# A change to a kernel

A Trainium2 kernel in raw Bass. Each change is traced through the code before it is run; then its result is given, and at the end why.

## The inputs

The reference program's inputs, by name, type and shape:

~~~text
L0_attn_x: float32 [4, 1024, 256]
L0_attn_Wq: float32 [256, 256]
L0_attn_bq: float32 [256]
L0_attn_Wk: float32 [256, 256]
L0_attn_bk: float32 [256]
L0_attn_Wv: float32 [256, 256]
L0_attn_bv: float32 [256]
L0_attn_Wo: float32 [256, 256]
L0_attn_bo: float32 [256]
L0_ffn_w_gate: float32 [8, 256]
L0_ffn_W1: float32 [8, 256, 1024]
L0_ffn_b1: float32 [8, 1024]
L0_ffn_W2: float32 [8, 1024, 256]
L0_ffn_b2: float32 [8, 256]
L1_attn_h_filter: float32 [4, 256]
L1_attn_g_filter: float32 [4, 256]
L1_attn_h_synth: float32 [4, 256]
L1_attn_g_synth: float32 [4, 256]
L1_attn_norm_gamma: float32 [256]
L1_attn_norm_beta: float32 [256]
L1_ffn_gate_w: float32 [8, 256]
L1_ffn_w1: float32 [8, 256, 256]
L1_ffn_b1: float32 [8, 256]
L1_ffn_w2: float32 [8, 256, 256]
L1_ffn_b2: float32 [8, 256]
~~~

## The kernel

This version passes the check below. Parts that the changes do not touch are left out, as marked.

~~~python
from contextlib import ExitStack
import concourse.bass as bass
from concourse import mybir
FP32 = mybir.dt.float32
BF16 = mybir.dt.bfloat16
I32 = mybir.dt.int32
ALU = mybir.AluOpType
ACT = mybir.ActivationFunctionType
AX = mybir.AxisListType
P = 128
B, S, D = 4, 1024, 256
N = B * S
H, HD = 16, 16
KC = D // P
NT = N // P
TB = S // P
E = 8
NH = B * H
L1, L2 = S // 2, S // 4
HALF = 512
SCALE = float(HD) ** -0.5
PARTS = 3
STACK = 6 * HD
# ... lines 24 to 29 stand in the diff
        self.nc, self.stack, self.sems = nc, stack, []
    def clear(self):
        for sem in self.sems:
            self.nc.gpsimd.sem_clear(sem)
    @staticmethod
    def label(name):
        n = Mem.uses[name] = Mem.uses.get(name, -1) + 1
        return f"{name}_{n}" if n else name
    def sb(self, name, shape, dt=FP32):
        return self.stack.enter_context(self.nc.sbuf_tensor(self.label(name), shape, dt))
    def ps(self, name, shape=(P, HALF), dt=FP32):
        return self.stack.enter_context(self.nc.psum_tensor(self.label(name), list(shape), dt))
    def sem(self, name):
        self.sems.append(self.stack.enter_context(self.nc.semaphore(self.label(name))))
        return self.sems[-1]
def wait_from(eng, sem, value):
    if not isinstance(value, int) or value > 0:
        eng.wait_ge(sem, value)
def wait_apart(eng, spare, sem, value):
    if not isinstance(value, int) or value > 0:
        eng.wait_ge(sem, value)
        eng.sem_inc(spare, 1)
def row_stats(nc, c, i):
    return nc.vector.bn_stats(c.six[:, bass.ds(i, 1), :].rearrange("p a d -> p (a d)"),
                       c.y[:, bass.ds(i, 1), :].rearrange("p a d -> p (a d)"))
def peeled(eng, count, body):
    body(0)
    with eng.Fori(1, count) as i:
        body(i)
def peeled_ends(eng, count, body):
    body(0, True, False)
    with eng.Fori(1, count - 1) as i:
        body(i, False, False)
    body(count - 1, False, True)
def stage_constants(nc, mem, c):
    c.ident = mem.sb("ident", [P, P])
    c.identb = mem.sb("identb", [P, P], BF16)
    zeroed, made = mem.sem("consts_zeroed"), mem.sem("consts_made")
    with nc.Block() as block:
        @block.gpsimd
        def _(pool):
            nc.gpsimd.memset(c.ident[:, :], 0.0).then_inc(zeroed, 1)
            nc.gpsimd.memset(c.identb[:, :], 0.0).then_inc(zeroed, 1)
            pool.wait_ge(zeroed, 2)
# ... lines 74 to 90 stand in the diff
        mem = Mem(nc, stack)
        w = mem.sb("w_qkv", [P, KC, 3 * D])
        bias = mem.sb("b_qk", [P, 2, KC])
# ... lines 94 to 96 left out
        part, stored = c.part, c.stored
        rest = [mem.sb(f"qk_rest{u}", [P, CH]) for u in range(2)]
        pq = [mem.ps(f"ps_qk{u}") for u in range(4)]
        pv = [mem.ps(f"ps_v{u}") for u in range(4)]
        loaded_w = mem.sem("a_weights")
        loaded_x = [mem.sem(f"a_x{h}") for h in range(2 * B)]
# ... lines 103 to 106 left out
        spare_p = mem.sem("a_spare")
        with nc.Block() as block:
            @block.sync
            def _(sp):
                sp.dma_start(w[:, :, :], a.wqkv.rearrange("(c p) n -> p c n", p=P)).then_inc(loaded_w, 16)
                sp.dma_start(bias[:, :, :], a.bqk).then_inc(loaded_w, 16)
                sp.dma_start(bv[:, :], a.bv.partition_broadcast(P)).then_inc(loaded_w, 16)
                def store(b):
                    for u in range(2):
                        for m in range(4):
                            sp.wait_ge(part3_ready, b * 8 + 4 * u + m + 1)
                            dst = (c.q_parts, c.k_parts)[m // 2]
                            sp.dma_start(
                                dst[b * H + (m % 2) * 8:b * H + (m % 2) * 8 + 8, :, :, u * CH:(u + 1) * CH]
                                .rearrange("h r s t -> (h r) s t"), part[m][:, :, :]).then_inc(stored[m], 16)
                for b in range(B):
                    store(b)
                    if b == 1:
# ... lines 125 to 131 stand in the diff
                def products(b):
                    for u in range(2):
                        pe.wait_ge(loaded_x[2 * b + u], 16)
# ... lines 135 to 168 left out
            def _(pool):
                def second(b):
                    for u in range(2):
                        for m in range(4):
                            wait_apart(pool, spare_p, rest_ready, b * 8 + 4 * u + m + 1)
                            nc.gpsimd.tensor_copy(part[m][:, 1, :], rest[m % 2][:, :]).then_inc(part2_ready, 1)
                for b in range(B):
                    second(b)
            @block.vector
            def _(dve):
# ... lines 179 to 187 left out
                def split(b):
                    for u in range(2):
# ... lines 190 to 195 left out
                        for t in range(4):
                            dve.wait_ge(v_ready, b * 8 + 4 * u + t + 1)
                            nc.vector.tensor_tensor(
                                c.v[:, b * H:(b + 1) * H, u * 4 + t, :],
                                pv[t][:, 0:D].rearrange("p (h r) -> p h r", h=H),
                                bv[:, :].rearrange("p (h r) -> p h r", h=H), ALU.add).then_inc(v_done, 1)
                dve.wait_ge(loaded_w, 48)
                for b in range(B):
                    split(b)
        mem.clear()
def stage_attention(nc, a, c):
    KT = TB
    with ExitStack() as stack:
        mem = Mem(nc, stack)
        qs, ks, slot_loaded = c.qs, c.ks, c.slot_loaded
# ... lines 211 to 222 stand in the diff
        LOADS, ROWS = 6 * 16, 7 * 16
        spare_p = mem.sem("b_spare")
        init = mem.sem("b_init")
        scores_ready, exp_done = mem.sem("b_scores"), mem.sem("b_exp")
        ring_ready, ring_used = mem.sem("b_ring_ready"), mem.sem("b_ring_used")
# ... lines 228 to 265 stand in the diff
            @block.sync
            def _(sp):
                for m in range(4):
                    sp.wait_ge(c.stored[m], 16 * 2 * B)
                def rows(u, at):
# ... lines 271 to 287 stand in the diff
                for j, v in enumerate(vpad):
                    pool.wait_ge(init, 2 * j + 1)
                    nc.gpsimd.memset(v[:, :, HD:HD + 1], 1.0).then_inc(init, 1)
                    pool.wait_ge(init, 2 * j + 2)
                    nc.gpsimd.memset(v[:, :, HD + 1:32], 0.0).then_inc(init, 1)
                pool.wait_ge(init, 5)
                def negate(n, u):
                    wait_apart(pool, spare_p, parts_done, n)
                    wait_apart(pool, spare_p, best_done, n + 1)
                    nc.gpsimd.tensor_scalar(neg[:, :], best[u % 2][:, :], -1.0, None, ALU.mult).then_inc(neg_order, 1)
                    wait_apart(pool, spare_p, neg_order, n * 2 + 1)
                    nc.gpsimd.tensor_copy(negp[u % 2][:, 0, :], neg[:, :]).then_inc(neg_order, 1)
                    wait_apart(pool, spare_p, neg_order, n * 2 + 2)
                    nc.gpsimd.tensor_tensor(negp[u % 2][:, 1, :], neg[:, :], negp[u % 2][:, 0, :],
                                            ALU.subtract).then_inc(parts_done, 1)
# ... lines 303 to 325 stand in the diff
                    nc.tensor.transpose(out[0:MAXROWS * KT, 0:P // 2].bitcast(BF16),
                                        negp[u % 2][:, :, :].rearrange("p s t -> p (s t)"),
                                        c.identb[:, :]).then_inc(ring_ready, 1)
                def pv(n, u, i):
                    pe.wait_ge(exp_done, n * KT + EDGES[i + 1])
                    if i == 0:
                        pe.wait_ge(v_copied, n + 1)
                        wait_from(pe, o_copied, n)
                    for kt in range(EDGES[i], EDGES[i + 1]):
                        probs = pt[:, kt, :].rearrange("p (b j q) -> p j b q", b=2, j=4)
                        for j in range(4):
# ... lines 337 to 350 stand in the diff
                        rows_unit(0, 0, at, ring[at % RING])
                        continue
                    if qt == 0 and half == 0:
# ... lines 354 to 362 stand in the diff
                            for j, (step, kind) in todo:
                                if step != kt or kind not in kinds:
                                    continue
# ... lines 366 to 388 stand in the diff
                            if kt == 1 and not (first and u == 0):
# ... lines 390 to 409 stand in the diff
                                wait_from(act, pv_done, (n - 1) * BURSTS + EDGES.index(kt) + 1)
# ... lines 411 to 427 stand in the diff
                    nc.vector.tensor_tensor(best[u % 2][:, :], unit_max[:, u % 2, 0, :], unit_max[:, u % 2, 1, :],
                                            ALU.max).then_inc(best_done, 1)
                def copy_rows(u, at, src):
# ... lines 431 to 447 stand in the diff
                        continue
                    reduce_unit(u, u, qt, half, at, ring[at % RING])
# ... lines 450 to 473 stand in the diff
        self.eng, self.sem, self.count = eng, sem, 0
    def __call__(self, instruction):
        instruction.then_inc(self.sem, 1)
        self.count += 1
        self.eng.wait_ge(self.sem, self.count)
def bcast(ap, shape):
    return ap.to_broadcast(shape)
def stage_output(nc, a, c, w2, w2_loaded):
# ... lines 482 to 586 stand in the diff
    with ExitStack() as stack:
        mem = Mem(nc, stack)
        loaded = [mem.sem(f"l_loaded{h}") for h in range(HALVES)]
        rows = src.rearrange("(i p) d -> p i d", p=P)
        with nc.Block() as block:
            @block.sync
            def _(sp):
                for h in range(HALVES):
                    sp.dma_start(c.y[:, h * HB:(h + 1) * HB, :], rows[:, h * HB:(h + 1) * HB, :])\
                        .then_inc(loaded[h], 16)
            @block.vector
            def _(dve):
                for h in range(HALVES):
                    dve.wait_ge(loaded[h], 16)
                    for i in range(h * HB, (h + 1) * HB):
                        row_stats(nc, c, i)
# ... lines 603 to 605 left out
        mem = Mem(nc, stack)
# ... lines 607 to 632 left out
            def _(act):
                act.wait_ge(var_ready, 1)
                nc.scalar.activation(root[:, :], var[:, :], ACT.Sqrt).then_inc(root_ready, 1)
# ... lines 636 to 639 left out
def stage_gate(nc, c, wgate, rows):
    HB, HALVES, BUFS, TURNS = TB // 2, 2 * B, 4, 6
    GROUPS, COLS = 4, TB * P // 4
    with ExitStack() as stack:
        mem = Mem(nc, stack)
# ... lines 645 to 648 left out
        p_tr = [mem.ps(f"g_ps_t{u}") for u in range(TURNS)]
        p_l, p_g = mem.ps("g_ps_logits_t"), mem.ps("g_ps_logits")
        loaded_w, cleared = mem.sem("g_weights"), mem.sem("g_cleared")
        ready, turned = mem.sem("g_ready"), mem.sem("g_turned")
# ... lines 653 to 655 left out
        stored = [mem.sem(f"g_stored{u}") for u in range(BUFS)]
# ... lines 657 to 661 left out
            def _(sp):
                sp.wait_ge(cleared, 1)
                sp.dma_start(wg[:, :, 0:E], wgate.rearrange("(c p) e -> p c e", p=P)).then_inc(loaded_w, 16)
                for h in range(HALVES):
                    sp.wait_ge(ready, h + 1)
                    sp.dma_start(halves[h], st[h % BUFS][:, :, :]).then_inc(stored[h % BUFS], 16)
                for u in range(BUFS):
                    sp.wait_ge(stored[u], 16 * (HALVES // BUFS))
            @block.gpsimd
            def _(pool):
                nc.gpsimd.memset(wg[:, :, :], 0.0).then_inc(cleared, 1)
# ... lines 673 to 766 left out
def stage_route(nc, c, tiles, fixed, rows, sums, late_loads=None, wide=1):
    with ExitStack() as stack:
        mem = Mem(nc, stack)
# ... lines 770 to 796 left out
        COLS = max(P, 2 * tiles)
# ... lines 798 to 801 left out
        made, shifted, ex_done = mem.sem("e_made"), mem.sem("e_shifted"), mem.sem("e_ex")
# ... lines 803 to 808 left out
            def _(sp):
                for b in range(B):
                    sp.dma_start(sums[b * S:(b + 1) * S, :], rows[b * S:(b + 1) * S, :]).then_inc(sums_copied, 16)
                sp.wait_ge(sums_copied, 16 * B)
# ... lines 813 to 830 left out
            def _(act):
                act.wait_ge(shifted, 1)
                nc.scalar.activation(t["ex"][:, :, :], t["ex"][:, :, :], ACT.Exp).then_inc(ex_done, 1)
                if late_loads is not None:
                    late_loads(act)
# ... lines 836 to 862 left out
                link(v.tensor_reduce(small["w2"][:, :], t["pr2"][:, :, :], axis=AX.X, op=ALU.max))
# ... lines 864 to 952 left out
def stage_experts_columns(nc, c, per, units, w1, w2, b2, func, rows, sums, finish=None):
    FC, T = D // P, per * P
# ... lines 955 to 957 left out
        mem = Mem(nc, stack)
# ... lines 959 to 964 left out
        p_y = [mem.ps(f"m_ps_y{n}") for n in range(2)]
# ... lines 966 to 1106 left out
def stage_experts_wide(nc, c, tiles, F, w1, w2, b2, func, rows, sums):
    FC, T = F // P, 2 * P
    BANKS = FC // 2
    with ExitStack() as stack:
        mem = Mem(nc, stack)
# ... lines 1112 to 1120 left out
        p_y = [mem.ps(f"m_ps_y{j}") for j in range(2)]
# ... lines 1122 to 1128 left out
        spare_p, spare_sp = mem.sem("m_spare"), mem.sem("m_spare_sp")
# ... lines 1130 to 1156 left out
                def add(t, u, n):
                    wait_apart(pool, spare_p, added[1 - u], n * 32 + u * 32)
                    for j in range(2):
                        wait_apart(pool, spare_p, idx_s, t * 2 + j + 1)
                        wait_apart(pool, spare_p, y_scaled, t * 2 + j + 1)
                        pool.indirect_dma_start(out=sums, out_offset=bass.IndirectOffsetOnAxis(ap=isc[u][j][:, :], axis=0),
                                                in_=ys[u][:, j, :], in_offset=None, bounds_check=N - 1,
                                                oob_is_err=False, compute_op=ALU.add).then_inc(added[u], 16)
# ... lines 1165 to 1257 left out
        mem = Mem(nc, stack)
        p_tr = [mem.ps(f"t_ps{u}") for u in range(4)]
        ready, turned, copied = mem.sem("t_ready"), mem.sem("t_turned"), mem.sem("t_copied")
        PAIRS = [(0, 2), (1, 3), (4, 6), (5, 7)]
        with nc.Block() as block:
            @block.vector
            def _(dve):
                nc.vector.memset(c.xe[:, :, :, L1:L1 + 2], 0.0)
                nc.vector.memset(c.xo[:, :, :, 0:1], 0.0)
                with dve.Fori(0, B) as b:
                    for t in range(TB):
                        normalised(nc, c, c.x2[:, bass.ds(b * TB + t, 1), :].rearrange("p a d -> p (a d)"),
                                   b * TB + t).then_inc(ready, 1)
# ... lines 1271 to 1295 left out
        mem = Mem(nc, stack)
# ... lines 1297 to 1307 left out
        qt = mem.sb("w_qt", [P, B, KC, 2, P])
# ... lines 1309 to 1311 left out
        den = mem.sb("w_den", [NH, L2])
        inv = [mem.sb(f"w_inv{u}", [P, KC, L2]) for u in range(2)]
        htt = mem.sb("w_ht", [P, B, KC, 2, P])
        banks = [mem.ps(f"w_ps{n}") for n in range(8)]
        loaded, order, made = mem.sem("w_loaded"), mem.sem("w_order"), mem.sem("w_made")
# ... lines 1317 to 1323 left out
        turned, qt_copied, ht_copied = mem.sem("w_turned"), mem.sem("w_qt_copied"), mem.sem("w_ht_copied")
# ... lines 1325 to 1335 left out
        HB = TB // 2
        PAIRS = TB // 2
# ... lines 1338 to 1343 left out
        def part(x, at, n, step=1):
            return lambda k: x[:, k, :, at:at + (n - 1) * step + 1:step]
        def of_batch(x, b, at, n, step=1):
# ... lines 1347 to 1349 left out
            def _(sp):
                sp.dma_start(fil[:, :, :, :], a.filters).then_inc(loaded, 16)
                sp.dma_start(gamma[:, :], a.gamma.partition_broadcast(P)).then_inc(affine_loaded, 16)
                sp.dma_start(beta[:, :], a.beta.partition_broadcast(P)).then_inc(affine_loaded, 16)
# ... lines 1354 to 1679 left out
    PARTS = 8
    EACH = NT // PARTS
    HALF = NT // 2
    def __init__(self, nc, c, mem, src, out):
        self.nc, self.c = nc, c
        self.src = src.rearrange("(i p) d -> p i d", p=P)
        self.out = out.rearrange("(i p) d -> p i d", p=P)
        self.rows = mem.sb("f_rows", [P, NT, D])
# ... lines 1688 to 1695 left out
        self.stored = mem.sem("f_stored")
# ... lines 1697 to 1715 left out
        for half in range(2):
# ... lines 1717 to 1747 left out
        for half in range(2):
# ... lines 1749 to 1759 left out
def build(nc, a, out):
    Mem.uses = {}
    c = Names()
    def dram(name, shape, dt=FP32):
        return nc.dram_tensor(name, shape, dt).ap()
    c.q_parts, c.k_parts = dram("q_parts", [NH, HD, PARTS, S], BF16), dram("k_parts", [NH, HD, PARTS, S], BF16)
    rows = [dram(f"rows{n}", [N, D]) for n in range(2)]
    sums = [dram(f"sums{n}", [N, D]) for n in range(2)]
    F0 = 4 * D
    WIDE = 2
    units = (N * 2 + E * (WIDE * P - 1)) // (WIDE * P)
# ... lines 1771 to 1774 left out
    with ExitStack() as stack:
        mem = Mem(nc, stack)
# ... lines 1777 to 1786 left out
        with ExitStack() as inner:
            m = Mem(nc, inner)
            w2 = m.sb("w2", [P, E * (F0 // P), D])
            late = m.sb("biases", [P, E * (F0 + D)])
            w2_loaded, b_loaded = m.sem("w2_loaded"), m.sem("b_loaded")
            flat = w2[:, :, :].rearrange("p f d -> p (f d)")
            half = E * (F0 // P) * D // 2
# ... lines 1794 to 1812 stand in the diff
            def late_loads(act):
                act.dma_start(b2, a.b2_0.partition_broadcast(P)).then_inc(b_loaded, 16)
                for e in range(E // 2, E):
                    act.dma_start(w2[:, e * FC:(e + 1) * FC, :], a.w2_0[e].rearrange("(f p) d -> p f d", p=P))\
                        .then_inc(w2_loaded, 16)
            stage_route(nc, c, most, None, rows[0], sums[0], late_loads, WIDE)
            with nc.Block() as block:
                @block.tensor
                def _(pe):
                    pe.wait_ge(w2_loaded, 16 * E)
                @block.vector
                def _(dve):
                    dve.wait_ge(b_loaded, 16)
            stage_experts_wide(nc, c, units, F0, a.w1_0, w2, b2, ACT.Gelu, rows[0], sums[0])
            m.clear()
        with ExitStack() as inner:
# ... lines 1829 to 1839 left out
            w2 = m.sb("w2_1", [P, E * KC, D])
# ... lines 1841 to 1850 left out
                def _(pe):
                    pe.wait_ge(loaded, 32)
                @block.vector
                def _(dve):
                    dve.wait_ge(loaded, 32)
# ... lines 1856 to 1893 left out
    rows = r.results[0]["out_rows"]
    return rows.reshape(B, J, 2, P, D).transpose(0, 1, 3, 2, 4).reshape(B, S, D)
~~~

## The check

Each version is built for the chip and then run in the instruction-level simulator with its race detector on. The run must end, and the outputs must be finite and agree with the reference within bounds. A version can fail by a data race, a semaphore race, a deadlock, NaN or inf, wrong values, a read of memory that it has not written, or a refusal by the build. The simulator fills memory that was never written with NaN and refuses most reads of bytes that still belong to an earlier tile. The race detector takes semaphore waits and drains, with what follows from them, as order. Queue order serves between TensorE's matmuls and transposes, except in the row-tile case below; on another engine it does not order a compute instruction's write after an earlier compute instruction's read, whatever the distance. It also counts as data races, when nothing orders them, two engines on one PSUM bank and 32-partition quadrant, reads included; two matmuls from different row tiles of one tiling mode into one bank and quadrant; and two Pool instructions in which different Q7 cores both read or both write the same 16 partitions, the cores being counted from each operand's start partition. A wait on an engine's compute instruction covers its earlier compute instructions. Most reads of SBUF or PSUM bytes last written under another tensor's name are refused, padding included.

## Change 1, to the kernel above

~~~diff
--- before.py
+++ after.py
@@ -24,6 +24,8 @@
 RING = 3
 MAXROWS = 2
 SLOTS = 4
+HEADS = 8
+BLOCKS = 8
 class Mem:
     uses = {}
     def __init__(self, nc, stack):
@@ -74,17 +76,31 @@
             for m in (c.ident, c.identb):
                 nc.gpsimd.affine_select(out=m[:, :], in_=m[:, :], compare_op=ALU.not_equal, fill=1.0, base=0,
                                         pattern=[[-1, P]], channel_multiplier=1).then_inc(made, 1)
-def load_slot(sp, c, g, u):
+def load_slot(sp, c, n, u):
     for dst, src, deep in ((c.qs, c.q_parts, True), (c.ks, c.k_parts, False)):
         at = 0
-        for n in (3, 2, 1):
+        for count in (3, 2, 1):
             if deep:
-                rows = src[bass.ds(g * SLOTS + u, 1), :, 0:n, :].rearrange("h r s t -> (h r) s t")
+                rows = src[bass.ds(n, 1), :, 0:count, :].rearrange("h r s t -> (h r) s t")
             else:
-                rows = src[bass.ds(g * SLOTS + u, 1), :, 3 - n:4 - n, :]
-                rows = rows.rearrange("h r s t -> (h r) s t").to_broadcast([HD, n, S])
-            sp.dma_start(dst[at:at + n * HD, u, :], rows).then_inc(c.slot_loaded[u], 16)
-            at += n * HD
+                rows = src[bass.ds(n, 1), :, 3 - count:4 - count, :]
+                rows = rows.rearrange("h r s t -> (h r) s t").to_broadcast([HD, count, S])
+            sp.dma_start(dst[at:at + count * HD, u, :], rows).then_inc(c.slot_loaded[u], 16)
+            at += count * HD
+def load_block(sp, c, g):
+    raw = c.o_raw[bass.ds(g * HEADS, HEADS), :, :]
+    sp.dma_start(c.raw[:, :, :].rearrange("p j f -> p (j f)"), raw[:, 0:HD, :]).then_inc(c.raw_loaded, 16)
+    sp.dma_start(c.den[:, :], raw[:, HD, :]).then_inc(c.den_loaded, 16)
+def store_reciprocals(sp, c, g):
+    sp.dma_start(c.o_inv[bass.ds(g, 1), :].rearrange("a (p f) -> (a p) f", p=P), c.rden[:, :]).then_inc(c.inv_stored, 16)
+def load_reciprocals(sp, c, g):
+    rows = c.o_inv[bass.ds(g, 1), :].rearrange("a (h f) -> (a h) f", h=HEADS).unsqueeze(1)
+    sp.dma_start(c.inv[:, :, :].rearrange("p j f -> p (j f)"), rows.to_broadcast([HEADS, HD, S])).then_inc(c.inv_loaded, 16)
+def scale_block(v, c, kb):
+    def split(x):
+        return x.rearrange("p j (b q) -> p j b q", b=2)
+    return v.tensor_tensor(c.o_t[:, bass.ds(kb, 1), :].rearrange("p a (b j q) -> p (a j) b q", b=2, j=4),
+                           split(c.raw[:, :, :]), split(c.inv[:, :, :]), ALU.mult).then_inc(c.scaled, 1)
 def stage_project(nc, a, c):
     CH = HALF
     with ExitStack() as stack:
@@ -125,7 +141,7 @@
                         for m in range(4):
                             sp.wait_ge(stored[m], 64)
                         for u in range(3):
-                            load_slot(sp, c, 0, u)
+                            load_slot(sp, c, u, u)
             @block.tensor
             def _(pe):
                 pe.wait_ge(loaded_w, 48)
@@ -211,12 +227,12 @@
         pt = c.probs
         vpad = [mem.sb(f"v_padded{u}", [P, KT, 32]) for u in range(2)]
         o_sb = mem.sb("o_transposed", [P, 2, 2 * P])
+        wo, bo, xin = c.wo, c.bo, c.xin
         unit_max = mem.sb("unit_max", [P, 2, 2, KT])
         best = [mem.sb(f"row_max{u}", [P, KT]) for u in range(2)]
         neg = mem.sb("neg_max", [P, KT])
         negp = [mem.sb(f"neg_parts{u}", [P, MAXROWS, KT], BF16) for u in range(2)]
         negt = [mem.sb(f"neg_rows{u}", [MAXROWS * KT, P], BF16) for u in range(2)]
-        rec = mem.sb("o_reciprocal", [P, 2 * KT])
         p_s = [mem.ps(f"ps_scores{u}", (P, S)) for u in range(2)]
         ring = [mem.ps(f"ps_ring{u}") for u in range(RING)]
         p_o = mem.ps("ps_o")
@@ -228,38 +244,36 @@
         best_done = mem.sem("b_best_done")
         neg_order, parts_done = mem.sem("b_neg_order"), mem.sem("b_parts")
         v_copied, pv_done, o_copied = mem.sem("b_v"), mem.sem("b_pv"), mem.sem("b_o")
-        rec_done = mem.sem("b_rec")
-        GROUPS = NH // SLOTS
-        FOLD_AT, ROWS_AT, COPY_AT = 4, 2, 1
+        GROUPS = NH // HEADS
+        ROWS_AT, COPY_AT = 2, 1
+        SPARES = -HEADS * (2 * KT + 1) % RING
         EDGES = (0, 3, 6, KT)
         BURSTS = len(EDGES) - 1
         def units(first, last, u):
             for kt in range(KT):
-                if not (last and u >= 2):
+                if not (last and u >= HEADS - 2):
                     yield kt, "max0"
-                if kt == ROWS_AT and not (last and u == SLOTS - 1):
+                if kt == ROWS_AT and not (last and u == HEADS - 1):
                     yield kt, "rows"
-                if not (last and u >= 2):
+                if not (last and u >= HEADS - 2):
                     yield kt, "max1"
-                if kt == FOLD_AT and u % 2 == 0 and not (first and u == 0):
-                    yield kt, "spare"
-                    yield kt, "fold"
+            if u == HEADS - 1 and not last:
+                for _ in range(SPARES):
+                    yield KT, "spare"
+        def taken(last, u, kt, kind):
+            return 1 + SPARES if (u, kt, kind, last) == (HEADS - 1, KT - 1, "max1", False) else 1
         FIRST_ROWS = 2 * KT + 4
         PROLOGUE = 2 * 2 * KT + 1
         def first_units():
             for at in range(PROLOGUE):
                 n = at - (at > FIRST_ROWS)
                 yield (at, None, 0, 0) if at == FIRST_ROWS else (at, n // (2 * KT), n % (2 * KT) // 2, n % 2)
-        PER_GROUP = SLOTS * (2 * KT + 1) + 2 * (SLOTS // 2)
-        assert PER_GROUP % RING == 0
+        PER_GROUP = HEADS * (2 * KT + 1) + SPARES
         def count_before(g, first, last, u):
             inside = sum(len(list(units(first, last, w))) for w in range(u))
-            if first:
-                return PROLOGUE + inside
-            return g * PER_GROUP + (PROLOGUE - 2 + inside)
+            return g * PER_GROUP + (PROLOGUE + inside)
         def bank(g, first, last, u, j):
-            base = PROLOGUE if first else PROLOGUE - 2
-            return ring[(base + sum(len(list(units(first, last, w))) for w in range(u)) + j) % RING]
+            return ring[(PROLOGUE + sum(len(list(units(first, last, w))) for w in range(u)) + j) % RING]
         def groups(eng, body):
             peeled_ends(eng, GROUPS, body)
         with nc.Block() as block:
@@ -271,17 +285,42 @@
                     sp.wait_ge(ring_used, at + 1)
                     sp.dma_start(qs[STACK:STACK + MAXROWS, u, :].rearrange("s (t q) -> s t q", t=KT),
                                  negt[u % 2][:, :]).then_inc(slot_loaded[u], 16)
+                def store_o(n, u):
+                    sp.wait_ge(o_copied, n + 1)
+                    sp.dma_start(c.o_raw[bass.ds(n + HEADS, 1), :, :].rearrange("a r (j f) -> (a j) r f", j=4), o_sb[:, u % 2, :])\
+                        .then_inc(c.o_stored[u % 2], 16)
                 def body(g, first, last):
-                    for u in range(SLOTS):
+                    for u in range(HEADS):
+                        n = g * HEADS + u
                         if first and u == 0:
                             rows(0, FIRST_ROWS)
-                        if not (last and u > 0):
-                            wait_from(sp, scores_ready, (g * SLOTS + u) * KT)
-                            load_slot(sp, c, g + (1 if u > 0 else 0), (u + 3) % SLOTS)
+                        if not (last and u >= HEADS - 3):
+                            wait_from(sp, scores_ready, n * KT)
+                            load_slot(sp, c, n + 3, (u + 3) % SLOTS)
+                        if not first:
+                            if u == 1:
+                                for p in range(2):
+                                    sp.wait_ge(c.o_stored[p], g * (HEADS // 2 * 16))
+                                sp.wait_ge(c.scaled, g)
+                                load_block(sp, c, g)
+                            if u == 3:
+                                sp.wait_ge(c.inverted, g)
+                                store_reciprocals(sp, c, g)
+                            if u == 4:
+                                sp.wait_ge(c.inv_stored, g * 16)
+                                load_reciprocals(sp, c, g)
+                        if not (first and u == 0):
+                            store_o(n - 1, u + 1)
                         for j, (_, kind) in enumerate(units(first, last, u)):
                             if kind == "rows":
                                 rows((u + 1) % SLOTS, count_before(g, first, last, u) + j)
+                        if last and u == HEADS - 3:
+                            sp.dma_start(wo[:, :, :], a.wo.rearrange("(c p) n -> p c n", p=P)).then_inc(c.wo_loaded, 16)
+                            sp.dma_start(bo[:, :], a.bo.partition_broadcast(P)).then_inc(c.bo_loaded, 16)
+                            for h in range(2):
+                                sp.dma_start(xin[h][:, :, :], c.tokens[0, h, :, :, :]).then_inc(c.x_loaded[h], 16)
                 groups(sp, body)
+                store_o(NH - 1, HEADS)
             @block.gpsimd
             def _(pool):
                 nc.gpsimd.memset(ks[STACK:STACK + MAXROWS, :, :], 1.0).then_inc(init, 1)
@@ -303,23 +342,28 @@
                 for u in range(2):
                     negate(u, u)
                 def body(g, first, last):
-                    for u in range(SLOTS):
-                        n = g * SLOTS + u
+                    for u in range(HEADS):
+                        n = g * HEADS + u
                         wait_apart(pool, spare_p, pv_done, (n - 1) * BURSTS)
                         nc.gpsimd.tensor_copy(vpad[u % 2][:, :, 0:HD], c.v[:, bass.ds(n, 1), :, :]
                                               .rearrange("p h t r -> p (h t) r")).then_inc(v_copied, 1)
-                        if not (last and u >= 2):
+                        if not (last and u >= HEADS - 2):
                             negate(n + 2, u)
                 groups(pool, body)
+                pool.wait_ge(c.bo_loaded, 16)
+                for h in range(2):
+                    pool.wait_ge(c.x_loaded[h], 16)
+                    nc.gpsimd.tensor_tensor(xin[h][:, :, :], xin[h][:, :, :],
+                                            bcast(bo[:, :].unsqueeze(1), [P, TB // 2, D]), ALU.add).then_inc(c.bias_added, 1)
             @block.tensor
             def _(pe):
                 def claim(at):
                     wait_from(pe, ring_used, at - RING + 1)
-                def max_unit(u, qt, half, at, out):
+                def max_unit(u, qt, half, at, out, count=1):
                     claim(at)
                     nc.tensor.matmul(out[:, :], qs[0:STACK, u, qt * P:(qt + 1) * P],
                                      ks[0:STACK, u, half * HALF:(half + 1) * HALF],
-                                     start=True, stop=True).then_inc(ring_ready, 1)
+                                     start=True, stop=True).then_inc(ring_ready, count)
                 def rows_unit(n, u, at, out):
                     pe.wait_ge(parts_done, n + 1)
                     claim(at)
@@ -337,14 +381,6 @@
                             mm = nc.tensor.matmul(p_o[32 * j:32 * j + 32, 0:2 * P], vpad[u % 2][:, kt, :],
                                                   probs[:, j, :, :], start=(kt == 0), stop=(kt == KT - 1))
                     mm.then_inc(pv_done, 1)
-                def fold_unit(n, at, out):
-                    pe.wait_ge(o_copied, n + 2)
-                    claim(at + 1)
-                    for blk in range(4):
-                        mm = nc.tensor.transpose(out[:, blk * P:(blk + 1) * P],
-                                                 o_sb[:, blk // 2, blk % 2 * P:(blk % 2 + 1) * P], c.ident[:, :])
-                        if blk >= 2:
-                            mm.then_inc(ring_ready, 1)
                 pe.wait_ge(init, 5)
                 for at, u, qt, half in first_units():
                     if u is None:
@@ -354,9 +390,9 @@
                         pe.wait_ge(slot_loaded[u], LOADS)
                     max_unit(u, qt, half, at, ring[at % RING])
                 def body(g, first, last):
-                    for u in range(SLOTS):
-                        n = g * SLOTS + u
-                        ahead = not (last and u >= 2)
+                    for u in range(HEADS):
+                        n = g * HEADS + u
+                        ahead = not (last and u >= HEADS - 2)
                         before = count_before(g, first, last, u)
                         todo = list(enumerate(units(first, last, u)))
                         def emit(kt, kinds):
@@ -366,23 +402,20 @@
                                 at, out = before + j, bank(g, first, last, u, j)
                                 if kind == "rows":
                                     rows_unit(n + 1, u + 1, at, out)
-                                elif kind == "fold":
-                                    fold_unit(n - 2, at - 1, out)
-                                elif kind == "spare":
-                                    continue
                                 else:
-                                    max_unit((u + 2) % SLOTS, kt, int(kind[3]), at, out)
+                                    max_unit((u + 2) % SLOTS, kt, int(kind[3]), at, out, taken(last, u, kt, kind))
                         for kt in range(KT):
                             if kt == 0:
-                                pe.wait_ge(slot_loaded[u], g * ROWS + ROWS)
+                                turn, ahead_turn = g * 2 + u // SLOTS, g * 2 + (u + 2) // SLOTS
+                                pe.wait_ge(slot_loaded[u % SLOTS], turn * ROWS + ROWS)
                                 if ahead:
-                                    pe.wait_ge(slot_loaded[(u + 2) % SLOTS], (g + (u >= 2)) * ROWS + LOADS)
+                                    pe.wait_ge(slot_loaded[(u + 2) % SLOTS], ahead_turn * ROWS + LOADS)
                             emit(kt, ("max0",))
                             wait_from(pe, exp_done, n * KT + kt - 1)
                             for half in range(2):
                                 mm = nc.tensor.matmul(p_s[kt % 2][:, half * HALF:(half + 1) * HALF],
-                                                      ks[:, u, kt * P:(kt + 1) * P],
-                                                      qs[:, u, half * HALF:(half + 1) * HALF],
+                                                      ks[:, u % SLOTS, kt * P:(kt + 1) * P],
+                                                      qs[:, u % SLOTS, half * HALF:(half + 1) * HALF],
                                                       start=True, stop=True)
                             mm.then_inc(scores_ready, 1)
                             emit(kt, ("rows", "max1"))
@@ -390,20 +423,17 @@
                                 pv(n - 1, u + 1, BURSTS - 1)
                             if kt in (4, 7):
                                 pv(n, u, (kt - 4) // 3)
-                            emit(kt, ("fold",))
                 groups(pe, body)
-                pv(NH - 1, SLOTS - 1, BURSTS - 1)
-                end = count_before(GROUPS - 1, False, True, SLOTS)
-                fold_unit(NH - 2, end, bank(GROUPS - 1, False, True, SLOTS, 1))
+                pv(NH - 1, HEADS - 1, BURSTS - 1)
             @block.scalar
             def _(act):
-                def copy_o(n, u, units_before):
+                def copy_o(n, u):
                     act.wait_ge(pv_done, (n + 1) * BURSTS)
-                    act.wait_ge(ring_ready, units_before)
+                    wait_from(act, c.o_stored[u % 2], (n - u % 2) * 8)
                     nc.scalar.activation(o_sb[:, u % 2, :], p_o[:, 0:2 * P], ACT.Copy).then_inc(o_copied, 1)
                 def body(g, first, last):
-                    for u in range(SLOTS):
-                        n = g * SLOTS + u
+                    for u in range(HEADS):
+                        n = g * HEADS + u
                         for kt in range(KT):
                             act.wait_ge(scores_ready, n * KT + kt + 1)
                             if kt in EDGES:
@@ -411,17 +441,17 @@
                             nc.scalar.activation(pt[:, kt, :], p_s[kt % 2][:, :], ACT.Exp, scale=SCALE)\
                                 .then_inc(exp_done, 1)
                             if kt == COPY_AT and not (first and u == 0):
-                                copy_o(n - 1, u + 1, count_before(g, first, last, u))
+                                copy_o(n - 1, u + 1)
                 groups(act, body)
-                copy_o(NH - 1, SLOTS - 1, count_before(GROUPS - 1, False, True, SLOTS))
+                copy_o(NH - 1, HEADS - 1)
             @block.vector
             def _(dve):
-                def reduce_unit(n, u, qt, half, at, src):
+                def reduce_unit(n, u, qt, half, at, src, count=1):
                     if half == 0 and qt == 0:
                         wait_from(dve, best_done, n - 1)
                     dve.wait_ge(ring_ready, at + 1)
                     nc.vector.tensor_reduce(unit_max[:, u % 2, half, qt:qt + 1], src[:, :], axis=AX.X,
-                                            op=ALU.max).then_inc(ring_used, 1)
+                                            op=ALU.max).then_inc(ring_used, count)
                 def combine(n, u, at):
                     dve.wait_ge(ring_used, at + 1)
                     wait_from(dve, parts_done, n - 1)
@@ -431,17 +461,7 @@
                     dve.wait_ge(ring_ready, at + 1)
                     nc.vector.tensor_copy(negt[u % 2][:, :], src[0:MAXROWS * KT, 0:P // 2].bitcast(BF16))\
                         .then_inc(ring_used, 1)
-                def normalise(n, pair, at, src):
-                    dve.wait_ge(ring_ready, at + 2)
-                    wait_from(dve, ring_used, at)
-                    o = src[:, :].rearrange("p (m r) -> p m r", r=32)
-                    nc.vector.reciprocal(rec[:, :], o[:, :, HD]).then_inc(rec_done, 1)
-                    dve.wait_ge(rec_done, pair + 1)
-                    nc.vector.sem_inc(ring_used, 1)
-                    nc.vector.tensor_tensor(
-                        c.ao[:, bass.ds(n, 2), :, :].rearrange("p h t r -> p (h t) r"),
-                        o[:, :, 0:HD], rec[:, :].unsqueeze(2).to_broadcast([P, 2 * KT, HD]),
-                        ALU.mult).then_inc(ring_used, 1)
+                nc.vector.sem_inc(c.scaled, 1)
                 for at, u, qt, half in first_units():
                     if u is None:
                         copy_rows(0, at, ring[at % RING])
@@ -450,24 +470,27 @@
                     if qt == KT - 1 and half == 1:
                         combine(u, u, at)
                 def body(g, first, last):
-                    for u in range(SLOTS):
-                        n = g * SLOTS + u
+                    for u in range(HEADS):
+                        n = g * HEADS + u
                         before = count_before(g, first, last, u)
                         for j, (kt, kind) in enumerate(units(first, last, u)):
                             at, src = before + j, bank(g, first, last, u, j)
                             if kind == "rows":
                                 copy_rows(u + 1, at, src)
-                            elif kind == "fold":
-                                normalise(n - 2, g * 2 + (u // 2 - 1), at - 1, src)
                             elif kind == "spare":
                                 continue
                             else:
-                                reduce_unit(n + 2, u, kt, int(kind[3]), at, src)
+                                reduce_unit(n + 2, u, kt, int(kind[3]), at, src, taken(last, u, kt, kind))
                                 if kt == KT - 1 and kind == "max1":
                                     combine(n + 2, u, at)
+                        if not first and u == 2:
+                            dve.wait_ge(c.den_loaded, g * 16)
+                            nc.vector.reciprocal(c.rden[:, :], c.den[:, :]).then_inc(c.inverted, 1)
+                        if not first and u == 5:
+                            dve.wait_ge(c.raw_loaded, g * 16)
+                            dve.wait_ge(c.inv_loaded, g * 16)
+                            scale_block(nc.vector, c, g - 1)
                 groups(dve, body)
-                end = count_before(GROUPS - 1, False, True, SLOTS)
-                normalise(NH - 2, NH // 2 - 1, end, bank(GROUPS - 1, False, True, SLOTS, 1))
         mem.clear()
 class Chain:
     def __init__(self, eng, sem):
@@ -482,105 +505,78 @@
     PAIRS, HB = TB // 2, TB // 2
     with ExitStack() as stack:
         mem = Mem(nc, stack)
-        wo = mem.sb("w_o", [P, KC, D])
-        bo = mem.sb("bo_all", [P, D])
-        xin = [mem.sb(f"c_x{u}", [P, HB, D]) for u in range(2)]
-        at = [mem.sb(f"c_attn{u}", [P, 2, D]) for u in range(2)]
-        ot = [mem.sb(f"c_attn_t{u}", [P, 2, KC, P]) for u in range(2)]
-        p_tr = [mem.ps(f"c_ps_t{u}") for u in range(2)]
-        p_y = [mem.ps(f"c_ps_y{u}") for u in range(2)]
-        loaded_w, loaded_b = mem.sem("c_weights"), mem.sem("c_loaded_bias")
-        loaded_x = [mem.sem(f"c_loaded_x{u}") for u in range(2)]
-        staged, bias_added = mem.sem("c_staged"), mem.sem("c_bias")
-        turned, copied, made = mem.sem("c_turned"), mem.sem("c_copied"), mem.sem("c_made")
-        summed, spare, spare_p = mem.sem("c_summed"), mem.sem("c_spare"), mem.sem("c_spare_pool")
-        ao = c.ao.rearrange("p (b h) t r -> p b h t r", b=B)
+        wo, bo = c.wo, c.bo
+        xin = c.xin + [mem.sb(f"c_x{u}", [P, HB, D]) for u in range(2, 4)]
+        p_y = [mem.ps(f"c_ps_y{u}") for u in range(4)]
+        made, summed = mem.sem("c_made"), mem.sem("c_summed")
+        LAST = (BLOCKS - 1) * 16 + 16
         FC = w2.shape[1] // E
         w2_experts = a.w2_0.rearrange("e (f p) d -> e p f d", p=P)
-        tokens = a.x.rearrange("(b h t p) d -> b h p t d", b=B, h=2, p=P)
         with nc.Block() as block:
             @block.sync
             def _(sp):
-                sp.dma_start(wo[:, :, :], a.wo.rearrange("(c p) n -> p c n", p=P)).then_inc(loaded_w, 16)
-                sp.dma_start(bo[:, :], a.bo.partition_broadcast(P)).then_inc(loaded_b, 16)
-                def load(b):
+                for p in range(2):
+                    sp.wait_ge(c.o_stored[p], NH // 2 * 16)
+                sp.wait_ge(c.scaled, BLOCKS)
+                load_block(sp, c, BLOCKS)
+                for b in range(1, 2):
                     for h in range(2):
-                        wait_from(sp, summed, b * PAIRS + 2 * h - 2)
-                        sp.dma_start(xin[h][:, :, :], tokens[bass.ds(b, 1), h, :, :, :]
-                                     .rearrange("b p t d -> (b p) t d")).then_inc(loaded_x[h], 16)
-                    sp.dma_start(w2[:, bass.ds(b * FC, FC), :], w2_experts[bass.ds(b, 1), :, :, :]
-                                 .rearrange("e p f d -> (e p) f d")).then_inc(w2_loaded, 16)
-                peeled(sp, B, load)
+                        sp.dma_start(xin[2 * b + h][:, :, :], c.tokens[b, h, :, :, :]).then_inc(c.x_loaded[2 * b + h], 16)
+                sp.wait_ge(c.inverted, BLOCKS)
+                store_reciprocals(sp, c, BLOCKS)
+                sp.dma_start(w2[:, 0:FC, :], w2_experts[0]).then_inc(w2_loaded, 16)
+                sp.wait_ge(c.inv_stored, LAST)
+                load_reciprocals(sp, c, BLOCKS)
+                for b in range(2, B):
+                    for h in range(2):
+                        sp.wait_ge(summed, (b - 2) * PAIRS + 2 * h + 2)
+                        sp.dma_start(xin[2 * (b % 2) + h][:, :, :], c.tokens[b, h, :, :, :])\
+                            .then_inc(c.x_loaded[2 * (b % 2) + h], 16)
+                    sp.dma_start(w2[:, (b - 1) * FC:b * FC, :], w2_experts[b - 1]).then_inc(w2_loaded, 16)
+                sp.dma_start(w2[:, (B - 1) * FC:B * FC, :], w2_experts[B - 1]).then_inc(w2_loaded, 16)
             @block.gpsimd
             def _(pool):
-                def add_bias(b):
+                for b in range(1, B):
                     for h in range(2):
-                        wait_apart(pool, spare_p, loaded_x[h], b * 16 + 16)
-                        nc.gpsimd.tensor_tensor(xin[h][:, :, :], xin[h][:, :, :],
+                        x = 2 * (b % 2) + h
+                        pool.wait_ge(c.x_loaded[x], b // 2 * 16 + 16)
+                        nc.gpsimd.tensor_tensor(xin[x][:, :, :], xin[x][:, :, :],
                                                 bcast(bo[:, :].unsqueeze(1), [P, HB, D]), ALU.add)\
-                            .then_inc(bias_added, 1)
-                pool.wait_ge(loaded_b, 16)
-                peeled(pool, B, add_bias)
+                            .then_inc(c.bias_added, 1)
             @block.tensor
             def _(pe):
-                def turn(i, s):
-                    pe.wait_ge(staged, i + 1)
-                    wait_from(pe, copied, i - 1)
+                pe.wait_ge(c.wo_loaded, 16)
+                for i in range(NT // 2):
+                    b, s = i // PAIRS, i % PAIRS
+                    wait_from(pe, summed, i - 3)
+                    pe.wait_ge(c.scaled, min(2 * b + 2, BLOCKS) + 1)
                     for j in range(2):
+                        t = 2 * s + j
                         for k in range(KC):
-                            col = (j * KC + k) * P
-                            mm = nc.tensor.transpose(p_tr[s % 2][:, col:col + P],
-                                                     at[s % 2][:, j, k * P:(k + 1) * P], c.ident[:, :])
-                    mm.then_inc(turned, 1)
-                def product(i, s):
-                    pe.wait_ge(copied, i + 1)
-                    wait_from(pe, summed, i - 1)
-                    for j in range(2):
-                        for k in range(KC):
-                            mm = nc.tensor.matmul(p_y[s % 2][:, j * D:(j + 1) * D], ot[s % 2][:, j, k, :],
+                            mm = nc.tensor.matmul(p_y[i % 4][:, j * D:(j + 1) * D],
+                                                  c.o_t[:, 2 * b + k, t * P:(t + 1) * P],
                                                   wo[:, k, :], start=(k == 0), stop=(k == KC - 1))
                     mm.then_inc(made, 1)
-                def pairs(b, first, last):
-                    for s in range(PAIRS):
-                        if not (last and s == PAIRS - 1):
-                            turn(b * PAIRS + s + 1, s + 1)
-                        product(b * PAIRS + s, s)
-                pe.wait_ge(loaded_w, 16)
-                turn(0, 0)
-                peeled_ends(pe, B, pairs)
-            @block.scalar
-            def _(act):
-                def stage(b, s):
-                    wait_from(act, turned, b * PAIRS + s - 1)
-                    nc.scalar.activation(at[s % 2][:, :, :].rearrange("p j (h r) -> p h j r", h=H),
-                                         ao[:, bass.ds(b + s // PAIRS, 1), :, s % PAIRS * 2:s % PAIRS * 2 + 2, :]
-                                         .rearrange("p b h t r -> p (b h) t r"), ACT.Copy).then_inc(staged, 1)
-                def copies(b, first, last):
-                    for s in range(PAIRS):
-                        if not (last and s == PAIRS - 1):
-                            stage(b, s + 1)
-                        act.wait_ge(turned, b * PAIRS + s + 1)
-                        wait_from(act, made, b * PAIRS + s - 1)
-                        nc.scalar.activation(ot[s % 2][:, :, :, :].rearrange("p j c n -> p (j c n)"),
-                                             p_tr[s % 2][:, :], ACT.Copy).then_inc(copied, 1)
-                stage(0, 0)
-                peeled_ends(act, B, copies)
             @block.vector
             def _(dve):
-                def add(b):
-                    for s in range(PAIRS):
-                        i = b * PAIRS + s
-                        dve.wait_ge(made, i + 1)
-                        if s % 2 == 0:
-                            dve.wait_ge(bias_added, b * 2 + s // 2 + 1)
-                        nc.vector.tensor_tensor(
-                            c.y[:, bass.ds(2 * i, 2), :].rearrange("p a d -> p (a d)"), p_y[s % 2][:, :],
-                            xin[s // 2][:, s % 2 * 2:s % 2 * 2 + 2, :].rearrange("p a d -> p (a d)"), ALU.add)\
-                            .then_inc(summed, 1)
-                        wait_apart(dve, spare, summed, i + 1)
-                        for j in range(2):
-                            row_stats(nc, c, 2 * i + j)
-                peeled(dve, B, add)
+                dve.wait_ge(c.den_loaded, LAST)
+                nc.vector.reciprocal(c.rden[:, :], c.den[:, :]).then_inc(c.inverted, 1)
+                for i in range(NT // 2):
+                    b, s = i // PAIRS, i % PAIRS
+                    if i == 5:
+                        dve.wait_ge(c.raw_loaded, LAST)
+                        dve.wait_ge(c.inv_loaded, LAST)
+                        scale_block(nc.vector, c, BLOCKS - 1)
+                    dve.wait_ge(made, i + 1)
+                    if s % 2 == 0:
+                        dve.wait_ge(c.bias_added, b * 2 + s // 2 + 1)
+                    nc.vector.tensor_tensor(
+                        c.y[:, 2 * i:2 * i + 2, :].rearrange("p a d -> p (a d)"), p_y[i % 4][:, :],
+                        xin[2 * (b % 2) + s // 2][:, s % 2 * 2:s % 2 * 2 + 2, :].rearrange("p a d -> p (a d)"), ALU.add)\
+                        .then_inc(summed, 1)
+                    dve.wait_ge(summed, i + 1)
+                    for j in range(2):
+                        row_stats(nc, c, 2 * i + j)
         mem.clear()
 def stage_load_stats(nc, c, src):
     HB, HALVES = TB // 2, B * 2
@@ -1794,19 +1790,36 @@
             c.v = flat[:, 0:half].rearrange("p (n t r) -> p n t r", n=NH, t=TB)
             c.probs = flat[:, half:2 * half].rearrange("p (t s) -> p t s", t=TB)
             c.y = flat[:, half:2 * half].rearrange("p (i d) -> p i d", d=D)
-            c.ao = late[:, 0:NH * TB * HD].rearrange("p (n t r) -> p n t r", n=NH, t=TB)
-            with ExitStack() as heads:
-                hm = Mem(nc, heads)
-                c.qs = hm.sb("q_stack", [STACK + MAXROWS, SLOTS, S], BF16)
-                c.ks = hm.sb("k_stack", [STACK + MAXROWS, SLOTS, S], BF16)
-                c.part = [hm.sb(f"qk_part{u}", [P, PARTS, HALF], BF16) for u in range(4)]
-                c.stored = [hm.sem(f"a_stored{u}") for u in range(4)]
-                c.slot_loaded = [hm.sem(f"b_slot{u}") for u in range(SLOTS)]
-                stage_project(nc, a, c)
-                stage_attention(nc, a, c)
-                hm.clear()
-            FC = F0 // P
-            stage_output(nc, a, c, w2, w2_loaded)
+            c.o_t = late[:, 0:BLOCKS * S].rearrange("p (n s) -> p n s", n=BLOCKS)
+            with ExitStack() as outer:
+                om = Mem(nc, outer)
+                c.wo, c.bo = om.sb("w_o", [P, KC, D]), om.sb("bo_all", [P, D])
+                c.xin = [om.sb(f"c_x{u}", [P, TB // 2, D]) for u in range(2)]
+                c.raw, c.inv = om.sb("o_raw_in", [P, 4, 2 * P]), om.sb("o_inv_in", [P, 4, 2 * P])
+                c.den, c.rden = om.sb("o_den", [P, HEADS * S // P]), om.sb("o_rden", [P, HEADS * S // P])
+                c.o_raw = dram("o_raw", [NH + HEADS, 32, S])
+                c.o_inv = dram("o_inv", [BLOCKS + 1, HEADS * S])
+                c.o_stored = [om.sem(f"o_stored{u}") for u in range(2)]
+                c.raw_loaded, c.den_loaded = om.sem("o_raw_loaded"), om.sem("o_den_loaded")
+                c.inverted, c.scaled = om.sem("o_inverted"), om.sem("o_scaled")
+                c.inv_stored, c.inv_loaded = om.sem("o_inv_stored"), om.sem("o_inv_loaded")
+                c.wo_loaded, c.bo_loaded = om.sem("c_weights"), om.sem("c_loaded_bias")
+                c.x_loaded = [om.sem(f"c_loaded_x{u}") for u in range(4)]
+                c.bias_added = om.sem("c_bias")
+                c.tokens = a.x.rearrange("(b h t p) d -> b h p t d", b=B, h=2, p=P)
+                with ExitStack() as heads:
+                    hm = Mem(nc, heads)
+                    c.qs = hm.sb("q_stack", [STACK + MAXROWS, SLOTS, S], BF16)
+                    c.ks = hm.sb("k_stack", [STACK + MAXROWS, SLOTS, S], BF16)
+                    c.part = [hm.sb(f"qk_part{u}", [P, PARTS, HALF], BF16) for u in range(4)]
+                    c.stored = [hm.sem(f"a_stored{u}") for u in range(4)]
+                    c.slot_loaded = [hm.sem(f"b_slot{u}") for u in range(SLOTS)]
+                    stage_project(nc, a, c)
+                    stage_attention(nc, a, c)
+                    hm.clear()
+                FC = F0 // P
+                stage_output(nc, a, c, w2, w2_loaded)
+                om.clear()
             stage_rstd(nc, c)
             b2 = late[:, E * F0:E * (F0 + D)].rearrange("p (e d) -> p e d", e=E)
             stage_gate(nc, c, a.gate_0, rows[0])
~~~

### Trace

1. The hunks in order.
 - Constants: adds HEADS = 8 and BLOCKS = 8.
 - `load_slot` takes a head number. New helpers load raw blocks, store and reload reciprocals, and scale.
 - `stage_project`: call adapted.
 - Attention: `rec` and its semaphore go, `fold` goes, and `SPARES`, `taken` and a new `count_before`/`bank` come in.
 - SP: `store_o`, block loads, reciprocals, early `wo`, `bo` and `xin` loads.
 - Pool: body over 8 heads, then the bias add on `xin[0:2]`.
 - PE: modulo-4 slots, a `count` on `max_unit`, no fold.
 - ACT: `copy_o` waits on `c.o_stored`. DVE: reciprocal and `scale_block`.
 - `stage_output`: transposes go; matmuls read `c.o_t`; four `p_y` banks.
 - `build`: `outer` scope with new SBUF tensors, DRAM `o_raw` and `o_inv`, and semaphores.

2. Ring counts. Units per head are 17, so a group has 136; `SPARES = -HEADS * (2 * KT + 1) % RING` is -136 % 3 = 2, and PER_GROUP is 138, a multiple of 3. PROLOGUE is 33. The last `max1` of u = 7 at index a increments by 3, and the next index is a + 3. Its `claim` waits for ring_used >= a + 1, met only after index a is reduced, and its bank (a + 3) % 3 is that of a. Index a + 4 reuses the bank of a - 2, already reduced. The ring closes. The increment of 3 on a matmul and a reduce is a separate matter: the Trainium skill's overview says compute semaphores increment by 1. The printed lines do not show whether the builder refuses 3, so this stays a risk.

3. Slots. Head n = 8g + u uses slot u % 4 on turn 2g + u // 4, and the wait is turn * 112 + 112. The head two on uses 2g + (u + 2) // 4; at u = 6 this is 2g + 2, right. Loads of n + 3 stop at last u >= 5, so head 63 is loaded at u = 4. Closed.

4. Data layout. `probs` columns are (b j q) viewed as j, b, q; `p_o` partition 32j + r holds columns (b q). `store_o` writes `o_raw[n + 8, r, j*256 + f]` from partitions (j r), 4 x 32 x 256 elements. Row 16 is the denominator from the ones column of `vpad`. `load_block(g)` reads rows 8g to 8g + 7, which are heads 8(g - 1) on. `c.den` is [128, 64], 8192 elements, matching 8 x 1024. `scale_block` writes back in b, j, q order, so `o_t` holds features on partitions, 8 heads per block, and `c.o_t[:, 2 * b + k, ...]` pairs with `wo[:, k, :]`. Layout closes, and `o_t` takes 8192 of `late`'s 10240 columns.

5. Block buffers. `c.scaled` starts at 1 from `nc.vector.sem_inc`. At group g SP waits scaled >= g, which is 1 + (g - 1) scalings, before overwriting `raw` and `den`. `inv` is written only after that wait too. `rden` is rewritten after den_loaded g * 16, issued after SP waited inv_stored (g - 1) * 16. Final values: den_loaded 7 * 16 + 16 = 128 = LAST; scaled ends at 9, which PE wants for b = 3. Closed.

6. SP order in the body. At u = 1 the wait is o_stored[p] >= 64g. By then store_o(8g - 1) was issued at u = 0, so heads 0 to 8g - 1 are issued, 4g of each parity: 64g. `inverted` at u = 3 needs DVE's end of u = 2, which needs only loads, rows and stores SP has already issued. No cycle.

7. Parity of the O buffers. In ACT the body calls `copy_o(n - 1, u + 1)`: head 0 comes with u = 2 and uses half 0, head 1 with 3 and half 1. The wait `(n - u % 2) * 8` gives 16 for head 2 and 16 for head 3, one earlier store each. The last call is `copy_o(NH - 1, HEADS - 1)`: head 63, u = 7, half 1, wait 62 * 8 = 496, which is 31 stores. That agrees.

8. Does SP follow the same parity? In the body, `store_o(n - 1, u + 1)` gives head 0 with 2, head 62 with 8 (last, u = 7): half 0. The tail is `store_o(NH - 1, HEADS)`: head 63 with u = 8, so 8 % 2 = 0. It reads `o_sb[:, 0, :]` and increments `c.o_stored[0]`, while head 63 was copied to half 1. Totals: o_stored[0] gets the even heads, 32 stores = 512, plus this one, 528. o_stored[1] gets heads 1 to 61, 31 stores = 496.

9. Who waits on them? `stage_output`'s SP begins `for p in range(2): sp.wait_ge(c.o_stored[p], NH // 2 * 16)`, that is 512 on both. For p = 0 it passes. For p = 1 the value stays 496, since no other line increments it. SP stops, so `load_block(sp, c, BLOCKS)` never issues, and DVE sits at den_loaded >= 128 with 112. PE fills four `p_y` banks and waits on `summed`; Pool waits on `x_loaded[2]`. The whole stage hangs.

10. Is something met earlier? The wait on o_stored[0] >= 512 has the stores of head 62 and head 63 both on that semaphore, and nothing waits for head 62's completion before head 63's store is issued. The DMA page of the Trainium skill warns that two DMAs in flight sharing a semaphore can fill each other's counts. A detector may name this first as a semaphore race. In simulated time head 62's store was issued a head earlier, so it has likely landed. Wrong data in block 7 would follow too, but is never reached.

11. Rest of `stage_output`. `summed` waits 2, 4, 6, 8 guard the reuse of `xin`; `x_loaded` wants 16 for b = 1 and 32 for b = 2, 3, but b = 3 uses indices 2 and 3 on their second load, right. PE's `summed` >= i - 3 guards four banks. w2 receives four experts in `c.v`'s half. Nothing more fails here.

12. Forecast: the tail store's parity leaves o_stored[1] at 496 against a wait for 512, so the run hangs on every schedule. The possible semaphore race on o_stored[0] just before it comes second, and a refusal of the increment by 3 third.

Verdict before the run: it deadlocks (chance of passing: 3 in 100).

### Result

The version deadlocked.

~~~text
DeadlockException: Deadlock detected!
simulate(): machine quiescent with 12 timeline(s) still parked — deadlock:
  The program has branches, so an instruction said to be still to come may never run.
  Core 0: SP is stuck at I-6713 (EventSemaphore, just before kernel.py:92): o_stored1 (Sem105) is 496 and must be >= 512. Everything found on this core that adds to it has run; SP I-1361 (DMACopy, kernel.py:290) is the last in program order.
  Core 0: DVE is stuck at I-6846 (Reciprocal, kernel.py:563): o_den_loaded (Sem107) is 112 and must be >= 128. SP I-6715 (DMACopy, kernel.py:93) would add 16, but comes 2 instructions after I-6713, where SP is stuck.
  Core 0: PE is stuck at I-6772 (EventSemaphore, just before kernel.py:556): c_summed (Sem158) is 0 and must be >= 1. DVE I-6849 (TensorTensor, kernel.py:573) would add 1, but comes 2 instru
~~~

## Trying a fix

Steps 8 and 9 found this fault. SP's `o_stored1` at 496 against 512 is the missing 32nd odd-head store; DVE's `o_den_loaded` 112 and PE's `c_summed` 0 follow from it. The tail `store_o` needs HEADS - 1, matching the tail `copy_o`.

~~~diff
--- before.py
+++ after.py
@@ -321,5 +321,5 @@
                                 sp.dma_start(xin[h][:, :, :], c.tokens[0, h, :, :, :]).then_inc(c.x_loaded[h], 16)
                 groups(sp, body)
-                store_o(NH - 1, HEADS)
+                store_o(NH - 1, HEADS - 1)
             @block.gpsimd
             def _(pool):
~~~

Head 63 is now read from half 1, where ACT copied it, and both store semaphores end at 32 * 16 = 512, so SP passes and the last block loads. The two final stores no longer share a semaphore. No count or space is added. The remaining risk is a second fault in `stage_output` or in the last block's scaling, which the hang kept from running; the recount of `scaled`, `inverted` and `x_loaded` closes. Chance of passing: 89 in 100.

The patched version passed the check.

The run confirms that the hang is gone and that no second fault stood behind it in the check; the patched version was not run on a chip. The patch cures the fault: head 63's store reads the half that ACT filled and counts on that half's semaphore. It adds no order and gives up nothing of the change. The loop's `store_o(n - 1, u + 1)` already agrees with `copy_o`, so the printed code shows no other place to mend.

## Why change 1 failed

The rule is the code's own arithmetic: a wait needs a count that the increments can supply, and a tail call must pick the same buffer half and semaphore as the producer's tail call. Before the change no store chose a half: `fold_unit(NH - 2, ...)` read both halves of `o_sb` after both copies. A chip would hang as well; the Trainium skill's page on hangs names unsatisfiable semaphore waits as a cause.

The trace in hindsight. The forecast was right; steps 8 and 9 decided it. The patched version settles the doubt of step 2 for this check: the increments by 3 stand unchanged there, so neither the build nor the simulator refuses them; the chip is not run. The race on `o_stored0` in step 10 was not reported, and the repair takes head 63's store off that semaphore. Wrong data in block 7 was never reached in the failing run, and the repaired call reads the right half.

To carry over. When a loop's work is shifted by one item and finished by a tail call, work out the tail's buffer parity against the producer's tail call, and add up each parity's semaphore against the final wait.
